# A change to a kernel

A Trainium2 kernel in Tile for eight cores. Each change is traced through the code before it is run; then its result is given, and at the end why.

## The inputs

From the reference program:

~~~python
kernel_name = 'mk_hybrid_d1_jaxref_r8_8b538b'
~~~

The reference program's inputs, by name, type and shape, before any split over the cores:

~~~text
L0_attn_a_x: bfloat16 [2, 1024, 128]
L0_attn_a_Wq: bfloat16 [128, 128]
L0_attn_a_Wk: bfloat16 [128, 128]
L0_attn_a_Wv: bfloat16 [128, 128]
L0_attn_a_Wo: bfloat16 [128, 128]
L0_attn_a_bo: bfloat16 [128]
L0_attn_b_Wq: bfloat16 [128, 128]
L0_attn_b_bq: bfloat16 [128]
L0_attn_b_Wk: bfloat16 [128, 128]
L0_attn_b_bk: bfloat16 [128]
L0_attn_b_Wv: bfloat16 [128, 128]
L0_attn_b_bv: bfloat16 [128]
L0_attn_b_Wo: bfloat16 [128, 128]
L0_attn_b_bo: bfloat16 [128]
L0_attn_b_gamma: bfloat16 [128]
L0_attn_b_beta: bfloat16 [128]
L0_ffn_router_w: bfloat16 [128, 8]
L0_ffn_router_b: bfloat16 [8]
L0_ffn_w1: bfloat16 [8, 128, 1024]
L0_ffn_w2: bfloat16 [8, 512, 128]
~~~

## The kernel

This version passes the check below. Parts that the changes do not touch are left out, as marked.

~~~python
import numpy as np
import concourse.bass as bass
from concourse import mybir
BF = mybir.dt.bfloat16
F32 = mybir.dt.float32
ACT = mybir.ActivationFunctionType
ALU = mybir.AluOpType
AX = mybir.AxisListType
ENG = mybir.EngineType
GROUPS = [list(range(8))]
P = 128
LNEXP = "natural_log_exp_and_others"
ISQ = float(1.0 / np.sqrt(8.0))
SHIFT = 1.15
C_ID, C_CAUSAL, C_SUB, C_C8, C_C448, C_E64, C_THR, C_TH3, C_IND, C_SEL, C_PW, C_SLOT, C_N = 0, 128, 256, 260, 268, 276, 284, 308, 332, 348, 364, 367, 373
def input_shard_spec():
    return {"L0_attn_a_x": ("core_a", None, None)}
def _const_table():
    k = np.arange(P)
    t = np.zeros((P, C_N), np.float32)
    t[:, C_ID:C_ID + 128] = np.eye(P)
    t[:, C_CAUSAL:C_CAUSAL + 128] = k[:, None] <= k[None, :]
# ... lines 23 to 29 left out
    t[:, C_THR:C_THR + 24] = np.tile(64.0 * np.arange(1, 4), 8)
    t[:, C_TH3:C_TH3 + 24] = np.repeat(np.arange(3), 8)
    t[:, C_IND:C_IND + 16] = k[:, None] // 8 == np.arange(16)[None, :]
    t[:, C_SLOT:C_SLOT + 6] = k[:, None] + 128 * np.arange(6)
    t[:, C_PW:C_PW + 3] = 8.0 ** np.arange(3)
    for g in range(4):
# ... lines 36 to 38 left out
def _core_table():
    t = np.zeros((4, P, 3), np.float32)
    c = np.arange(P) // 32
    for j in range(4):
        t[j, :, 0] = c < j
        t[j, :, 1] = -(c >= j).astype(np.float32)
        t[j, :, 2] = -256.0 * (4 - j) + 1e-5
    return t.reshape(4 * P, 3)
def kernel(tc, ins, outs):
    with tc.manual_schedule(engines={ENG.PE, ENG.Activation, ENG.DVE, ENG.Pool, ENG.SP}):
        _kernel(tc, ins, outs)
def _kernel(tc, ins, outs):
# ... lines 51 to 53 left out
    V, S, T, G = nc.vector, nc.scalar, nc.tensor, nc.gpsimd
    D = nc.sync
    const_d = nc.inline_tensor(_const_table())
    core_d = nc.inline_tensor(_core_table())
    with tc.sbuf_pool(name="w", bufs=1) as w, tc.sbuf_pool(name="act", bufs=1) as a, tc.sbuf_pool(name="rot", bufs=5) as rot, tc.sbuf_pool(name="rotu", bufs=9) as rotu:
        warm = w.tile([P, 512], BF, name="warm")
        V.memset(warm[:], 0.0)
        x_sb = w.tile([P, 8, P], BF, name="x_sb")
# ... lines 62 to 64 left out
        xo_sb = w.tile([P, 2, P], BF, name="xo_sb")
        D.dma_start(out=xo_sb[:], in_=x[0, bass.ds(jj * 256, 256), :].rearrange("(b p) c -> p b c", p=P))
        wa = w.tile([P, 4, P], BF, name="wa")
        cst = w.tile([P, C_N], F32, name="cst")
        S.dma_start(out=cst[:], in_=const_d[:, :])
        for i, n in ((0, "Wq"), (1, "Wk"), (3, "Wo"), (2, "Wv")):
            S.dma_start(out=wa[:, i, :], in_=ins["L0_attn_a_" + n][:, :])
        S.preload_act_table_set(LNEXP)
        ct = w.tile([P, 3], F32, name="ct")
        D.dma_start(out=ct[:], in_=core_d[bass.ds(jj * 128, 128), :])
        xr_sb = w.tile([P, 2, P], BF, name="xr_sb")
        D.dma_start(out=xr_sb[:], in_=x[0, bass.ds(jj * 256, 256), :].rearrange("(p b) c -> p b c", b=2))
        def bcast_row(name, key, n):
            t = w.tile([P, n], BF, name=name)
            D.dma_start(out=t[:], in_=ins[key][:].rearrange("(o n) -> o n", o=1).broadcast_to([P, n]))
            return t
        bo_a = bcast_row("bo_a", "L0_attn_a_bo", P)
        rw = w.tile([P, 8], BF, name="rw")
        D.dma_start(out=rw[:], in_=ins["L0_ffn_router_w"][:, :])
        rb = bcast_row("rb", "L0_ffn_router_b", 8)
        w1 = w.tile([P, 8, 1024], BF, name="w1")
        w2 = w.tile([P, 8, 4, P], BF, name="w2")
        w1o = [w.tile([P, 1024], BF, name="w1o%d" % q) for q in range(3)]
        w2o = [w.tile([P, 4, P], BF, name="w2o%d" % q) for q in range(3)]
# ... lines 89 to 91 left out
        wb = w.tile([P, 4, P], BF, name="wb")
        for i, n in enumerate(("Wq", "Wk", "Wv", "Wo")):
            D.dma_start(out=wb[:, i, :], in_=ins["L0_attn_b_" + n][:, :])
        bqr = w.tile([1, 4, 3, 32], BF, name="bqr")
        one_b = w.tile([1, 256], BF, name="one_b")
        bqc = w.tile([P, 1], BF, name="bqc")
# ... lines 98 to 100 left out
        bv = w.tile([P, 1], BF, name="bv")
# ... lines 102 to 104 left out
        bet = bcast_row("bet", "L0_attn_b_beta", P)
        ident = cst[:, C_ID:C_ID + 128]
        causal = cst[:, C_CAUSAL:C_CAUSAL + 128]
        sub = cst[:, C_SUB:C_SUB + 4]
# ... lines 109 to 113 left out
        eps = w.tile([P, 1], F32, name="eps")
        V.memset(eps[:], 1e-5)
        ones32 = w.tile([P, P], F32, name="ones32")
        V.memset(ones32[:], 1.0)
        at = a.tile([P, 2, 256], F32, name="at")
        V.memset(at[:, 1, 0:128], 0.0)
        xm = a.tile([P, 8, 129], F32, name="xm")
        V.memset(xm[:, :, 128:129], 1.0)
        ones_b = w.tile([P, 256], BF, name="ones_b")
        G.memset(ones_b[:], 1.0)
        ones24 = w.tile([P, 24], F32, name="ones24")
        G.memset(ones24[:], 1.0)
        scan = [a.tile([P, 25], F32, name="scan%d" % i) for i in range(2)]
        for i in range(2):
            G.memset(scan[i][:, 0:1], 0.0)
        kst = w.tile([P, 4, 1024], BF, name="kst")
        vst = w.tile([P, 8, 16, 17], BF, name="vst")
        slot_id = w.tile([P, 704], mybir.dt.float16, name="slot_id")
        G.iota(slot_id[:], pattern=[[1, 704]], base=0, channel_multiplier=0, allow_small_or_imprecise_dtypes=True)
        ident_b = w.tile([P, P], BF, name="ident_b")
        G.tensor_copy(ident_b[:], ident)
        ident_h = w.tile([P, P], mybir.dt.float16, name="ident_h")
        oh_z = {t: a.tile([P, 3, 8], BF, name="oh_" + t) for t in "123"}
        for t in "123":
            G.memset(oh_z[t][:, 0, :], 0.0)
        def warm_pe(ps, n):
            for _ in range(n):
                T.matmul(ps, warm[:, 0:128], warm[:, 0:ps.shape[-1]], start=True, stop=True)
        def rstd(var, tag, nb, scale=1.0, a=a):
            lnv = a.tile([P, nb], F32, name="lnv_" + tag)
            r = a.tile([P, nb], F32, name="r_" + tag)
            S.activation(lnv[:], var, ACT.Ln, bias=eps[:], scale=scale)
            S.activation(r[:], lnv[:], ACT.Exp, scale=-0.5)
            return r
        def stats2(srcs, tag):
            st = a.tile([P, 2, 6], F32, name="st_" + tag)
            mv = a.tile([P, 2, 2], F32, name="mv_" + tag)
            for b in range(2):
                V.bn_stats(st[:, b, :], srcs[b])
            for b in range(2):
                V.bn_aggr(mv[:, b, :], st[:, b, :])
            return mv
        def ln_apply(dst, src, mv, r, b):
            V.tensor_scalar(dst, src, mv[:, b, 0:1], r[:, b:b + 1], ALU.subtract, ALU.mult)
        rw32 = w.tile([P, 8], F32, name="rw32")
        csum = w.tile([P, 8], F32, name="csum")
        with tc.psum_pool(name="psA", bufs=1) as pa:
            wps = pa.tile([P, 512], F32, name="wps")
            warm_pe(wps, 8)
            st8 = a.tile([P, 8, 6], F32, name="st8")
            mean = a.tile([P, 8], F32, name="mean8")
            dm = a.tile([P, 8], F32, name="dm8")
            var = a.tile([P, 8], F32, name="var8")
# ... lines 167 to 171 left out
            V.scalar_tensor_tensor(dm[:], dm[:], 32.0, dm[:], ALU.mult, ALU.mult)
            V.tensor_scalar(mean[:], mean[:], 0.5, None, ALU.mult)
            V.tensor_tensor(var[:], var[:], dm[:], ALU.add)
            r8 = rstd(var[:], "x", 8, 1.0 / 128)
            mvo = stats2([xo_sb[:, 0, :], xo_sb[:, 1, :]], "o")
            a_ps = pa.tile([P, P], F32, name="a_ps")
            b_ps = pa.tile([P, P], F32, name="b_ps")
            ab = w.tile([P, 2, P], F32, name="ab")
            T.matmul(a_ps[:], wa[:, 0, :], wa[:, 1, :], start=True, stop=True)
            S.activation(ab[:, 0, :], a_ps[:], ACT.Copy, scale=0.01)
            ro = rstd(mvo[:, :, 1], "o", 2)
            tp = pa.tile([P, P], BF, name="woT_ps", tag="s_ps")
            T.transpose(tp[:], wa[:, 3, :], ident_b[:])
            woT = w.tile([P, P], BF, name="woT")
            warm_pe(wps[:], 3)
            wr = a.tile([P, 8], F32, name="wr8")
            V.tensor_scalar(wr[:], r8[:], ct[:, 0:1], None, ALU.mult)
            wn = a.tile([P, 8], F32, name="wn8")
            V.scalar_tensor_tensor(wn[:], mean[:], -1.0, wr[:], ALU.mult, ALU.mult)
            xon = a.tile([P, 2, P], F32, name="xon")
            def xon_part(q):
                V.tensor_scalar(xon[:, q, :], xo_sb[:, q, :], mvo[:, q, 0:1], ro[:, q:q + 1], ALU.subtract, ALU.mult)
            def xm_part(b):
                if b == 7:
                    G.tensor_scalar(xm[:, b, 0:128], x_sb[:, b, :], wr[:, b:b + 1], wn[:, b:b + 1], ALU.mult, ALU.add)
                elif b in (2, 5):
                    S.activation(xm[:, b, 0:128], x_sb[:, b, :], ACT.Identity, scale=wr[:, b:b + 1], bias=wn[:, b:b + 1])
                else:
                    V.tensor_scalar(xm[:, b, 0:128], x_sb[:, b, :], wr[:, b:b + 1], wn[:, b:b + 1], ALU.mult, ALU.add)
            m_ps = pa.tile([P, 129], F32, name="m_ps")
            def m_mm(b):
                T.matmul(m_ps[:], xm[:, b, 0:128], xm[:, b, :], start=(b == 0), stop=(b == 5))
            ur = a.tile([P, 8], F32, name="ur8")
            un = a.tile([P, 8], F32, name="un8")
            uh = a.tile([P, 2, 8], BF, name="uh8")
            uns = a.tile([P, 1], F32, name="uns")
            def s_mm(k):
                for b in range(8):
                    T.matmul(s_ps[:], x_sb[:, b, :], uh[:, k, b:b + 1], start=(k == 0 and b == 0), stop=False)
            s_ps = pa.tile([P, 1], F32, name="s_ps", tag="wps")
            G.tensor_scalar(ur[:], r8[:], ct[:, 1:2], None, ALU.mult)
            G.tensor_copy(uh[:, 0, :], ur[:])
            G.tensor_tensor(un[:], mean[:], ur[:], ALU.mult)
# ... lines 215 to 229 left out
            xoT_ps = pa.tile([P, 256], F32, name="xoT_ps")
            for b in range(2):
                T.transpose(xoT_ps[:, b * P:(b + 1) * P], xon[:, b, :], ident)
            T.matmul(b_ps[:], wa[:, 2, :], woT[:], start=True, stop=True)
            xoT = a.tile([P, 256], F32, name="xoT")
# ... lines 235 to 239 left out
            g_ps = pa.tile([P, 256], F32, name="g_ps")
            T.matmul(g_ps[:], ab[:, 0, :], xoT[:], start=True, stop=True)
            gT = a.tile([P, 256], F32, name="gT")
            S.copy(gT[:], g_ps[:])
            xv_ps = pa.tile([P, 2, P], F32, name="xv_ps")
# ... lines 245 to 248 left out
            xv = a.tile([P, 2, 129], F32, name="xv")
            G.memset(xv[:, :, 128:129], 1.0)
            S.copy(xv[:, :, 0:128], xv_ps[:])
            m_sb = a.tile([P, 129], F32, name="m_sb")
            S.copy(m_sb[:], m_ps[:])
            at_ps = [pa.tile([P, 256], F32, name="at_ps%d" % k, tag=("xoT_ps", "g_ps")[k]) for k in range(2)]
# ... lines 255 to 257 left out
            mb = a.tile([P, 129], F32, name="mb")
# ... lines 259 to 262 left out
            s_mm(1)
            T.matmul(s_ps[:], ones32[:], uns[:], start=False, stop=True)
            s_sb = a.tile([P, 1], F32, name="s_sb")
            V.tensor_copy(s_sb[:], s_ps[:])
            mb_ps = pa.tile([P, P], F32, name="mb_ps", tag="a_ps")
            T.matmul(mb_ps[:], m_sb[:, 0:128], ab[:, 1, :], start=True, stop=True)
            S.copy(mb[:, 0:128], mb_ps[:])
            y_ps = [pa.tile([P, 129], F32, name="y_ps%d" % b, tag=("b_ps", "xv_ps")[b]) for b in range(2)]
            for b in range(2):
                for k in range(2):
                    T.matmul(y_ps[b][:], at[:, k, b::2], xv[:, k, :], start=(k == 0), stop=False)
                T.matmul(y_ps[b][:, 0:128], s_sb[:].broadcast_to([P, P]), ab[:, 1, :], start=False, stop=False)
                T.matmul(y_ps[b][:], gT[:, b::2], mb[:], start=False, stop=True)
            cs_ps = pa.tile([P, 8], F32, name="cs_ps", tag="s_ps")
            T.matmul(cs_ps[:], ones32[:], rw32[:], start=True, stop=True)
            S.copy(csum[:], cs_ps[:])
            xob = a.tile([P, 2, P], F32, name="xob")
            for b in range(2):
                G.tensor_tensor(xob[:, b, :], xr_sb[:, b, :], bo_a[:], ALU.add)
            den = a.tile([P, 2], F32, name="den")
            x1 = a.tile([P, 2, P], F32, name="x1")
            st_x1 = a.tile([P, 2, 6], F32, name="st_x1")
            for b in range(2):
                V.tensor_scalar(den[:, b:b + 1], y_ps[b][:, 128:129], ct[:, 2:3], None, ALU.add)
                V.reciprocal(den[:, b:b + 1], den[:, b:b + 1])
                if b == 1:
                    V.bn_stats(st_x1[:, 0, :], x1[:, 0, :])
                V.scalar_tensor_tensor(x1[:, b, :], y_ps[b][:, 0:128], den[:, b:b + 1], xob[:, b, :], ALU.mult, ALU.add)
        ind_b = w.tile([P, 16], BF, name="ind_b")
        wqk = w.tile([P, 2, 4, 3, 32], BF, name="wqk")
        upper_b = w.tile([P, P], BF, name="upper_b")
        e64_b = w.tile([P, 4, 8], BF, name="e64_b")
        wo32 = w.tile([P, P], F32, name="wo32")
        sel_b = w.tile([16, 16], BF, name="sel_b")
        sub_b = w.tile([P, 4], BF, name="sub_b")
        wk2 = w.tile([P, P], F32, name="wk2")
        wkh = w.tile([P, 16], F32, name="wkh")
        fb = {}
        def early_consts():
            G.tensor_tensor(upper_b[:], causal, ident, ALU.subtract)
            G.tensor_copy(ident_h[:], ident)
            G.memset(e64_b[:, 0:2, :], 0.0)
            for k in range(2):
                G.tensor_scalar(e64_b[:, 2 + k, :], cst[:, C_E64:C_E64 + 8], 1.0 / 128, None, ALU.mult)
        def late_consts():
            for k in range(3):
                G.tensor_copy(wqk[:, 0, :, k, :], wb[:, 0, :].rearrange("p (g i) -> p g i", g=4))
                G.tensor_copy(wqk[:, 1, :, k, :], wb[:, 1, :].rearrange("p (g i) -> p g i", g=4))
            G.tensor_copy(bqs[:], bqc[:])
            G.tensor_copy(wo32[:], wb[:, 3, :])
            G.tensor_copy(sel_b[:], cst[0:16, C_SEL:C_SEL + 16])
        bob = a.tile([P, P], F32, name="bob")
        bqs = w.tile([P, 1], F32, name="bqs")
        G.memset(one_b[:], 1.0)
        def weight_consts(pf):
            ps = pf.tile([P, 149], F32, name="wc_ps", tag="b4")
            T.matmul(ps[:, 5:21], ones32[:], wkh[:], start=True, stop=True)
            T.matmul(ps[:, 21:149], bv[:].broadcast_to([P, P]), wb[:, 3, :], start=True, stop=True)
            return ps
        def weight_consts_evac(ps):
            V.scalar_tensor_tensor(ind_b[:], ps[:, 5:21], SHIFT * SHIFT, cst[:, C_IND:C_IND + 16], ALU.mult, ALU.mult)
            V.tensor_tensor(bob[:], ps[:, 21:149], bo_b[:], ALU.add)
        def ffn(xin, tag, hl, res, a=a, last=None, st=None):
            nk = 2 if hl else 1
            sc = scan[0 if hl else 1]
            with tc.psum_pool(name="psF" + tag, bufs=1, reuse_waits="tile") as pf, tc.psum_pool(name="psG" + tag, bufs=3, reuse_waits="tile") as pg:
                wps = pf.tile([P, 512], F32, name="wps", tag="b2")
                t_ps = [pf.tile([P, P], F32, name="t_ps%d" % b, tag=("b0", "b4")[b]) for b in range(2)]
                lg_ps = pf.tile([P, 2, 8], F32, name="lg_ps", tag="b1")
                rt_ps = pf.tile([P, 5, 8], F32, name="rt_ps", tag="b3")
                tT = a.tile([P, 2, P], F32, name="tT_" + tag)
                mv = a.tile([P, 2, 2], F32, name="mv_" + tag)
                for b in range(2):
                    T.transpose(t_ps[b][:], xin[b], ident)
                    S.copy(tT[:, b, :], t_ps[b][:])
                for b in range(2):
                    T.matmul(lg_ps[:, b, :], tT[:, b, :], rw32[:], start=True, stop=True)
                warm_pe(wps[:], 8)
                for b in range(2):
                    if b == 0 and st is not None:
                        continue
                    if st is None:
                        st = a.tile([P, 2, 6], F32, name="st_" + tag)
                    V.bn_stats(st[:, b, :], xin[b])
                for b in range(2):
                    V.bn_aggr(mv[:, b, :], st[:, b, :])
                r = rstd(mv[:, :, 1], tag, 2, a=a)
                lt = a.tile([P, 2, 8], F32, name="lt_" + tag)
                ng = a.tile([P, 2, 8], F32, name="ng_" + tag)
                mn = a.tile([P, 2], F32, name="mn_" + tag)
                key = a.tile([P, 2, 8], F32, name="key_" + tag)
                km = a.tile([P, 2], F32, name="km_" + tag)
                ohp = oh_z[tag]
                oh = ohp[:, 1:3, :]
                nmr = a.tile([P, 2], F32, name="nmr_" + tag)
                for b in range(2):
                    V.scalar_tensor_tensor(lt[:, b, :], csum[:], mv[:, b, 0:1], lg_ps[:, b, :], ALU.mult, ALU.subtract)
                for b in range(2):
                    V.scalar_tensor_tensor(ng[:, b, :], lt[:, b, :], r[:, b:b + 1], rb[:], ALU.mult, ALU.subtract)
                V.scalar_tensor_tensor(nmr[:], mv[:, :, 0], -1.0, r[:], ALU.mult, ALU.mult)
                xnf = a.tile([P, 2, P], F32, name="xnf_" + tag)
                xh = a.tile([P, nk, 2, P], BF, name="xh_" + tag)
                for b in range(2):
                    if hl:
                        S.activation(xnf[:, b, :], xin[b], ACT.Identity, scale=r[:, b:b + 1], bias=nmr[:, b:b + 1])
                        G.tensor_copy(xh[:, 0, b, :], xnf[:, b, :])
                        G.tensor_tensor(xh[:, 1, b, :], xnf[:, b, :], xh[:, 0, b, :], ALU.subtract)
                    else:
                        S.activation(xh[:, 0, b, :], xin[b], ACT.Identity, scale=r[:, b:b + 1], bias=nmr[:, b:b + 1])
                V.tensor_reduce(mn[:], ng[:], AX.X, ALU.min)
                for b in range(2):
                    V.scalar_tensor_tensor(key[:, b, :], ng[:, b, :], mn[:, b:b + 1], c8, ALU.is_equal, ALU.mult)
                V.tensor_reduce(km[:], key[:], AX.X, ALU.max)
                V.tensor_tensor(oh, key[:], km[:].unsqueeze(2).broadcast_to([P, 2, 8]), ALU.is_equal)
                ex = a.tile([P, 2, 8], F32, name="ex_" + tag)
                prob = a.tile([P, 2], F32, name="prob_" + tag)
                for b in range(2):
                    S.activation(ex[:, b, :], ng[:, b, :], ACT.Exp, scale=-1.0, bias=mn[:, b:b + 1], accum_out=prob[:, b:b + 1])
                S.preload_act_table(ACT.Silu)
                one = ones_b[:, 0:128]
                for b in range(2):
                    T.matmul(rt_ps[:, 0, :], one, oh[:, b, :], start=(b == 0), stop=(b == 1))
                twice = lambda t: t.unsqueeze(1).broadcast_to([P, 2, 2, 8])
                T.matmul(rt_ps[:, 1:5, :], one, e64_b[:], start=True, stop=False)
                T.matmul(rt_ps[:, 1:5, :], one, twice(ohp[:, 0:2, :]), start=False, stop=False)
                T.matmul(rt_ps[:, 1:5, :], upper_b[:], twice(oh), start=False, stop=True)
                warm_pe(wps[:], 5)
                ov = a.tile([P, 8, 3], F32, name="ov_" + tag)
                dd = a.tile([P, 8], F32, name="dd_" + tag)
                ohg = a.tile([P, 2, 8], F32, name="ohg_" + tag)
                pa_ = a.tile([P, 2, 8], F32, name="pa_" + tag)
                pb_ = a.tile([P, 2, 8], F32, name="pb_" + tag)
                sa = a.tile([P, 2], F32, name="sa_" + tag)
                sb = a.tile([P, 2], F32, name="sb_" + tag)
                disp = a.tile([P, 2, 704], BF, name="disp_" + tag)
                oc = a.tile([1, 3, 8], F32, name="oc_" + tag)
                oe = a.tile([1, 3], F32, name="oe_" + tag)
                op = a.tile([1, 3], F32, name="op_" + tag)
                oi = a.tile([1, 1], mybir.dt.int32, name="oi_" + tag)
                slot = a.tile([P, 2], mybir.dt.float16, name="slot_" + tag)
                def disp_part(b, lo, hi):
                    V.tensor_scalar(disp[:, b, lo:hi], slot_id[:, lo:hi], sb[:, b:b + 1], sa[:, b:b + 1], ALU.subtract, ALU.is_equal)
                V.tensor_tensor(ov[:], rt_ps[:, 0, :].unsqueeze(2).broadcast_to([P, 8, 3]), thr.rearrange("p (a b) -> p a b", a=8), ALU.is_gt)
                V.scalar_tensor_tensor(ohg[:], rt_ps[:, 1:3, :], 64.0, oh, ALU.is_ge, ALU.mult)
                V.tensor_tensor_scan(sc[:, 1:25], ones24[:], ov[:].rearrange("p a b -> p (a b)"), 0.0, ALU.mult, ALU.add)
                V.tensor_tensor(pa_[:], oh, rt_ps[:, 3:5, :], ALU.mult)
                V.scalar_tensor_tensor(dd[:], sc[:, 0:22:3], 64.0, c448, ALU.mult, ALU.add)
                V.tensor_tensor(oc[:], sc[0:1, 3:25:3].unsqueeze(1).broadcast_to([1, 3, 8]), th3[0:1].rearrange("p (a b) -> p a b", a=3), ALU.is_le)
                V.tensor_reduce(sa[:], pa_[:], AX.X, ALU.add)
                for b in range(2):
                    V.scalar_tensor_tensor(pb_[:, b, :], ohg[:, b, :], 1.0, dd[:], ALU.mult, ALU.mult, accum_out=sb[:, b:b + 1])
                V.tensor_reduce(oe[:], oc[:], AX.X, ALU.add)
                disp_part(0, 0, 256)
                V.scalar_tensor_tensor(op[:], oe[:], 7.0, cst[0:1, C_PW:C_PW + 3], ALU.min, ALU.mult)
                disp_part(1, 0, 256)
                with nc.allow_low_precision(reason="small integers"):
                    V.tensor_reduce(oi[:], op[:], AX.X, ALU.add)
# ... lines 420 to 424 left out
                for q, reg in enumerate(regs):
                    D.dma_start(out=w1o[q][:], in_=ins["L0_ffn_w1"][bass.ds(reg, 1)].rearrange("a c f -> c (a f)"))
                for q, reg in enumerate(regs if hl else regs[:1]):
                    D.dma_start(out=w2o[q][:], in_=ins["L0_ffn_w2"][bass.ds(reg, 1)].rearrange("a (k p) d -> p (a k) d", p=P))
                xs = a.tile([P, nk, 704], BF, name="xs_" + tag)
                xa_ps = [[(pg if k else pf).tile([P, 256], F32, name="xa_ps%d%d" % (k, q), tag="h_ps" if k else ("b4", "b2")[q]) for q in range(2)] for k in range(nk)]
                xb_ps = pf.tile([P, nk, 192], F32, name="xb_ps", tag="b3")
                for q in range(2):
                    for k in range(nk):
                        for b in range(2):
                            T.matmul(xa_ps[k][q][:], xh[:, k, b, :], disp[:, b, q * 256:(q + 1) * 256], start=(b == 0), stop=(b == 1))
                for q in range(2):
                    if hl:
                        S.copy(xs[:, 0, q * 256:(q + 1) * 256], xa_ps[0][q][:])
                        V.tensor_copy(xs[:, 1, q * 256:(q + 1) * 256], xa_ps[1][q][:])
                    elif q == 0:
                        S.copy(xs[:, 0, 0:256], xa_ps[0][0][:])
                    else:
                        V.tensor_copy(xs[:, 0, 256:512], xa_ps[0][1][:])
                def dispatch_overflow():
                    for k in range(nk):
                        for b in range(2):
                            T.matmul(xb_ps[:, k, :], xh[:, k, b, :], disp[:, b, 512:704], start=(b == 0), stop=(b == 1))
                    V.tensor_copy(xs[:, :, 512:704], xb_ps[:])
                dT = a.tile([P, 6, 2, P], BF, name="dT_" + tag)
                slots = a.tile([P, 2, P], mybir.dt.float16, name="slots_" + tag)
                sl_ps = pf.tile([P, 2, P], F32, name="sl_ps", tag="b0")
                def make_dT():
                    for b in range(2):
                        T.matmul(sl_ps[:, b, :], slot[:, b:b + 1].broadcast_to([P, P]), ident_h[:], start=True, stop=True)
                    S.copy(slots[:], sl_ps[:])
                    for c in range(6 if hl else 4):
                        G.tensor_scalar(dT[:, c, :, :], slots[:], cst[:, C_SLOT + c:C_SLOT + c + 1], None, ALU.is_equal)
                ovr = []
                if not hl:
                    pk_ = V.value_load(oi[0:1, 0:1], min_val=0, max_val=511)
                    ovr.extend(V.snap((pk_ >> (3 * i)) & 7) for i in range(3))
                def copy_w2(q):
                    V.tensor_copy(w2o[q][:], w2[:, bass.ds(ovr[q], 1), :, :].rearrange("p a b c -> p (a b) c"))
                yA_ps = {}
                u_of = {}
                def up_mm(j):
                    h_ps = pg.tile([P, 8, 64], F32, name="h_ps", tag="h_ps")
                    xsl = xs[:, :, j * 64:(j + 1) * 64]
                    for ch in range(8):
                        wt = w1[:, j, ch * P:(ch + 1) * P] if j < 8 else w1o[j - 8][:, ch * P:(ch + 1) * P]
                        for k in range(nk):
                            T.matmul(h_ps[:, ch, :], wt, xsl[:, k, :], start=(k == 0), stop=(k == nk - 1))
                    return h_ps
                u32_of = {}
                def up_act(j, h_ps):
                    si = rot.tile([P, 256], F32, name="si")
                    S.activation(si[:], h_ps[:, 0:4, :].rearrange("p a b -> p (a b)"), ACT.Silu)
                    u_of[j] = rotu.tile([P, nk, 256], BF, name="u%d" % nk)
                    gg = h_ps[:, 4:8, :].rearrange("p a b -> p (a b)")
                    if hl:
                        u32_of[j] = rot.tile([P, 256], F32, name="u32")
                        V.tensor_tensor(u32_of[j][:], si[:], gg, ALU.mult)
                    else:
                        V.tensor_tensor(u_of[j][:, 0, :], si[:], gg, ALU.mult)
                def split(j):
                    if hl:
                        S.copy(u_of[j][:, 0, :], u32_of[j][:])
                        V.tensor_tensor(u_of[j][:, 1, :], u32_of[j][:], u_of[j][:, 0, :], ALU.subtract)
                def down(c):
                    js = (2 * c, 2 * c + 1) if c < 5 else (10,)
                    yA_ps[c] = pf.tile([P, P], F32, name="yA_ps%d" % c, tag=("b2", "b0", "b1", "b3", "b2", "b0")[c])
                    for ch in range(4):
                        for k in range(nk):
                            for j in js:
                                wt = w2[:, j, ch, :] if j < 8 else w2o[j - 8][:, ch, :]
                                T.matmul(yA_ps[c][64 * (j % 2):64 * (j % 2) + 64, :], u_of[j][:, k, ch * 64:(ch + 1) * 64], wt,
                                         start=(ch == 0 and k == 0), stop=(ch == 3 and k == nk - 1))
                ys = a.tile([P, nk, 6, P], BF, name="ys_" + tag)
                def evac(c):
                    n = P if c < 5 else 64
                    S.copy(ys[0:n, 0, c, :], yA_ps[c][0:n, :])
                    if hl:
                        V.tensor_tensor(ys[0:n, 1, c, :], yA_ps[c][0:n, :], ys[0:n, 0, c, :], ALU.subtract)
                o_ps = []
                def combine(cs, first, last):
                    if first:
                        o_ps.extend((pg.tile([P, P], F32, name="o_ps0", tag="h_ps"), pf.tile([P, P], F32, name="o_ps1", tag="b4")) if not hl
                                    else (pg.tile([P, P], F32, name="o_ps0", tag="h_ps"), pf.tile([P, P], F32, name="o_ps1", tag="b1")))
                    for b in range(2):
                        n = 0
                        for c in cs:
                            rows = P if c < 5 else 64
                            for k in range(nk):
                                T.matmul(o_ps[b][:], dT[0:rows, c, b, :], ys[0:rows, k, c, :], start=(first and n == 0), stop=(last and n == nk * len(cs) - 1))
                                n += 1
                prev = None
                for j in range(11):
                    if j == 8 and not hl:
                        down(2)
                    h = up_mm(j)
                    up_act(j, h)
                    if prev is not None:
                        split(prev)
                    prev = j
                    if not hl and j in (6, 7):
                        copy_w2(j - 5)
                    if not hl and j in (3, 4):
                        V.tensor_scalar(dT[:, j + 1, :, :], slots[:], cst[:, C_SLOT + j + 1:C_SLOT + j + 2], None, ALU.is_equal)
                    if j == 1:
                        make_dT()
                        dispatch_overflow()
                        if hl:
                            late_consts()
                            G.memset(vst[:, :, :, 16:17], 1.0)
                    elif j == 4:
                        V.reciprocal(prob[:], prob[:])
                        if hl:
                            V.tensor_tensor(wk2[:], wb[:, 1, :], wb[:, 1, :], ALU.mult)
                    elif j == 5:
                        if hl:
                            V.tensor_reduce(wkh[:], wk2[:].rearrange("p (h d) -> p h d", h=16), AX.X, ALU.add)
                    elif j == 9 and hl:
                        wc = weight_consts(pf)
                    lag = 6 if hl else 4
                    if j >= lag and j % 2 == 0 and (hl or j < 8):
                        down((j - lag) // 2)
                    if not hl and j == 10:
                        down(3)
                    if j >= lag + 2 and j % 2 == 0:
                        evac((j - lag - 2) // 2)
                    if not hl and j == 10:
                        combine((0, 1), True, False)
                        evac(3)
                split(prev)
                if hl:
                    down(3)
                    evac(2)
                down(4)
                if hl:
                    evac(3)
                    combine((0, 1, 2), True, False)
                evac(4)
                down(5)
                if not hl:
                    combine((2,), False, False)
                combine((3,), False, False)
                evac(5)
                if hl:
                    weight_consts_evac(wc)
                S.preload_act_table_set(LNEXP)
                combine((4,), False, False)
                combine((5,), False, True)
                if hl:
                    warm_pe(pf.tile([P, 512], F32, name="wps2", tag="b2")[:], 6)
                if last is not None:
                    last()
                for b in range(2):
                    V.scalar_tensor_tensor(res[b], o_ps[b][:], prob[:, b:b + 1], xin[b], ALU.mult, ALU.add)
        early_consts()
        def tail(a, ctxn, cT_ps, o_ps, x3, wps, check=None):
            cT = a.tile([P, 2, P], F32, name="cT")
            st = a.tile([P, 2, 6], F32, name="st_Y")
            mv = a.tile([P, 2, 2], F32, name="mv_Y")
            lnv = a.tile([P, 2], F32, name="lnv_Y")
            r = a.tile([P, 2], F32, name="r_Y")
            x3g = a.tile([P, 2, P], F32, name="x3g")
            for b in range(2):
                T.matmul(o_ps[b], ident, xnb[:, b, :], start=True, stop=False)
            for b in range(2):
                T.transpose(cT_ps[b], ctxn[:, b, :], ident)
                S.copy(cT[:, b, :], cT_ps[b])
            for b in range(2):
                T.matmul(o_ps[b], cT[:, b, :], wo32[:], start=False, stop=True)
            for b in range(2):
                V.bn_stats(st[:, b, :], o_ps[b])
            for b in range(2):
                V.bn_aggr(mv[:, b, :], st[:, b, :])
            if check is not None:
                check()
            warm_pe(wps[:].rearrange("p a b -> p (a b)"), 6)
            S.activation(lnv[:], mv[:, :, 1], ACT.Ln, bias=eps[:])
            S.activation(r[:], lnv[:], ACT.Exp, scale=-0.5)
            for b in range(2):
                V.scalar_tensor_tensor(x3g[:, b, :], o_ps[b], mv[:, b, 0:1], gam[:], ALU.subtract, ALU.mult)
            for b in range(2):
                V.scalar_tensor_tensor(x3[:, b, :], x3g[:, b, :], r[:, b:b + 1], x2b[:, b, :], ALU.mult, ALU.add)
        x2 = a.tile([P, 2, P], F32, name="x2")
        ffn([x1[:, b, :] for b in range(2)], "1", True, [x2[:, b, :] for b in range(2)], st=st_x1)
        G.memset(kst[96:100, :, :], 1.0)
        ag = [a.tile([P, 8, 256], BF, name="ag%d" % k) for k in range(2)]
        qst = w.tile([P, 4, 4, 256], BF, name="qst")
        xn3 = a.tile([P, 2, P], F32, name="xn3")
        xT3 = [a.tile([P, 256], BF, name="xT3_%d" % k) for k in range(2)]
        x3 = a.tile([P, 2, P], F32, name="x3")
        okz = a.tile([P, 2, 16], F32, name="okz")
        okm = a.tile([P, 1], F32, name="okm")
        oki = a.tile([1, 1], mybir.dt.int32, name="oki")
        ctxn = a.tile([P, 2, P], F32, name="ctxn")
        xnb = a.tile([P, 2, P], F32, name="xnb")
        x2b = a.tile([P, 2, P], F32, name="x2b")
        rz = a.tile([P, 2, 16], F32, name="rz")
        with tc.psum_pool(name="psC", bufs=1, reuse_waits="tile") as psc, tc.sbuf_pool(name="pt", bufs=12) as ppt:
            def q_mask(g, s, eng):
                eng.tensor_scalar(qst[0:100, g, s, :], qrep[0:100, g, :], sub[0:100, s:s + 1], None, ALU.mult)
            def bank(name, tag, shape):
                return psc.tile(shape, F32, name=name, tag=tag)
            kps = []
            def k0_mm(i, ks=(0, 1)):
                for k in ks:
                    T.matmul(kps[i][0:96, :], wqk[:, 1, 0, :, :].rearrange("p a b -> p (a b)"),
                             ag[k][:, bass.ds(avT + i, 1), :].rearrange("p a b -> p (a b)"), start=(k == 0), stop=(k == 1))
            def k0_hi(i, copy):
                copy(kst[0:96, 0, i * 256:(i + 1) * 256], kps[i][0:96, :])
            def k0_lo(i, c0=0, c1=256):
                kk = kst[64:96, 0, i * 256 + c0:i * 256 + c1]
                V.tensor_tensor(kk, kps[i][64:96, c0:c1], kk, ALU.subtract)
# ... lines 637 to 639 left out
            def score(n, pool, tag):
                u0 = sum(sizes[:n])
                m = sizes[n]
                s_ps = pool.tile([P, m if n < 2 else 3, 512], F32, name="s_ps", tag=tag)
                pt = ppt.tile([P, 3, 512], BF, name="pt")
                for i in range(m):
                    u = units[u0 + i]
                    g, pr, kb = u // 16, u // 8 % 2, u % 8
                    T.matmul(s_ps[:, i, :], kst[0:100, g, kb * P:(kb + 1) * P],
                             qst[0:100, g, 2 * pr:2 * pr + 2, :].rearrange("p a b -> p (a b)"), start=True, stop=True)
                    where[u] = pt[:, i, :]
                return lambda: S.activation(pt[:, 0:m, :], s_ps[:, 0:m, :], ACT.Exp, scale=ISQ)
            with tc.psum_pool(name="psQ", bufs=1) as pq:
                mv = stats2([x2[:, 0, :], x2[:, 1, :]], "B")
                r = rstd(mv[:, :, 1], "B", 2)
                q_of = [pq.tile([P, 256], F32, name="q%d_ps" % g)[:] for g in range(3)]
                wps = pq.tile([P, 1, 512], F32, name="nq_ps", tag="s0")[:, 0, :]
                n_ps = wps[:, 0:256]
                kB = bank("k0_ps2", "B", [P, 2, 256])
                tq = pq.tile([P, 2, 512], F32, name="tq_ps", tag="s1")
                t_ps = tq[:, 0, 0:256]
                q_of.append(kB[:, 1, :])
                qf_ps = bank("qf_ps", "A", [P, 256])[:]
                warm_pe(wps, 2)
                for b in range(2):
                    ln_apply(xn3[:, b, :], x2[:, b, :], mv, r, b)
                    T.transpose(t_ps[:, b * P:(b + 1) * P], xn3[:, b, :], ident)
                for g in range(4):
                    T.matmul(q_of[g][0:96], bqr[0:1, g, :, :].rearrange("p a b -> p (a b)"), one_b[:], start=True, stop=False)
                with tc.collective(replica_groups=GROUPS, shared_outs=[ag[0][:], ag[1][:]], sems=2) as cc:
                    S.copy(xT3[0][:], t_ps)
# ... lines 671 to 676 left out
                qsq = a.tile([P, 256], BF, name="qsq")
                S.activation(qsq[:], qf_ps, ACT.Square, bias=bqs[:])
                def q_mm(g):
                    for k in range(2):
                        T.matmul(q_of[g][0:96], wqk[:, 0, g, :, :].rearrange("p a b -> p (a b)"), xT3[k][:], start=False, stop=(k == 1))
                q_mm(0)
                T.matmul(n_ps[0:16, :], ind_b[:], qsq[:], start=True, stop=True)
                for g in range(1, 4):
                    q_mm(g)
                lnc = a.tile([16, 256], F32, name="lnc")
                cc_b = a.tile([16, 256], BF, name="cc_b")
                S.activation(lnc[:], n_ps[0:16, :], ACT.Ln, bias=eps[0:16, :])
                S.activation(cc_b[:], lnc[:], ACT.Exp, scale=0.5)
                qrep = a.tile([P, 4, 256], BF, name="qrep")
                kA = bank("k0_ps0", "A", [P, 256])
# ... lines 692 to 694 left out
                def q_hi(g):
                    S.copy(qrep[0:100, g, :], q_of[g][0:100])
                def q_lo(g):
                    V.tensor_tensor(qrep[32:64, g, :], q_of[g][32:64], qrep[32:64, g, :], ALU.subtract)
# ... lines 699 to 706 left out
                k0_mm(0, (0,))
                warm_pe(wps, 2)
                k0_mm(0, (1,))
                k0_mm(1)
                k0_mm(2)
                warm_pe(wps, 1)
                k0_hi(0, S.copy)
                k0_hi(1, S.copy)
# ... lines 715 to 725 left out
                for g in range(4):
                    for s in range(4):
                        if g or s > 1:
                            q_mask(g, s, G)
                for b in range(2):
                    G.tensor_tensor(xnb[:, b, :], xn3[:, b, :], bob[:], ALU.add)
                    G.tensor_tensor(x2b[:, b, :], x2[:, b, :], bet[:], ALU.add)
            with tc.psum_pool(name="psS", bufs=2, reuse_waits="tile") as pss:
                k_cur = [None]
                def k_mm(g, i, ks=(0, 1)):
                    if ks[0] == 0:
                        k_cur[0] = bank("kg_ps", "B", [P, 512])
                    k_ps = k_cur[0]
                    for k in ks:
                        T.matmul(k_ps[0:96, :], wqk[:, 1, g, :, :].rearrange("p a b -> p (a b)"), ag[k][:, bass.ds(avT + 2 * i, 2), :],
                                 start=(k == 0), stop=(k == 1))
                    if ks[-1] == 0:
                        return
                    kk = kst[:, g, i * 512:(i + 1) * 512]
                    V.tensor_copy(kk[0:96], k_ps[0:96, :])
                    V.tensor_tensor(kk[64:96], k_ps[64:96, :], kk[64:96], ALU.subtract)
                def v_mm(half):
                    v_ps = bank("v_ps", "A", [P, 4, P])
                    for q in range(4):
                        kb = half * 4 + q
                        o = (kb % 2) * P
                        for k in range(2):
                            T.matmul(v_ps[:, q, :], ag[k][:, bass.ds(avT + kb // 2, 1), o:o + P].rearrange("p a b -> p (a b)"), wb[:, 2, :],
                                     start=(k == 0), stop=(k == 1))
                    ks = slice(half * 4, half * 4 + 4)
                    vp = v_ps[:].rearrange("p q (h d) -> p q h d", h=16)
                    V.tensor_copy(vst[:, ks, :, 0:8], vp)
                    V.tensor_tensor(vst[:, ks, :, 8:16], vp, vst[:, ks, :, 0:8], ALU.subtract)
                c_of = {}
                def pv(pair, s, qb, k0=0, k1=8, opened=False):
                    h = 2 * pair + s
                    for kb in range(k0, k1):
                        T.matmul(c_of[h, qb], where[8 * pair + kb][:, s * 256 + qb * P:s * 256 + (qb + 1) * P],
                                 vst[:, kb, h, :], start=(kb == 0 and not opened), stop=(kb == 7 and (not opened or s + qb == 2)))
                def ctx_part(cs, h0):
                    n = cs[0].shape[1]
                    hs = slice(h0, h0 + n)
                    cx = [rot.tile([P, 8, 8], F32, name="cx") for qb in range(2)]
                    for qb in range(2):
                        V.tensor_scalar(rz[:, qb, hs], cs[qb][:, :, 16], 1e-30, None, ALU.max)
                        V.tensor_reduce(cx[qb][:, 0:n, :], cs[qb][:, :, 0:16].rearrange("p h (t d) -> p h d t", t=2), AX.X, ALU.add)
                    V.reciprocal(rz[:, :, hs], rz[:, :, hs])
                    for qb in range(2):
                        V.tensor_tensor(ctxn[:, qb, :].rearrange("p (h d) -> p h d", h=16)[:, hs, :], cx[qb][:, 0:n, :],
                                        rz[:, qb, hs].unsqueeze(2).broadcast_to([P, n, 8]), ALU.mult)
                def c_bank(name, tag, qbs, h0, n):
                    t = bank(name, tag, [P, len(qbs), n, 17])
                    for i, qb in enumerate(qbs):
                        for h in range(n):
                            c_of[h0 + h, qb] = t[:, i, h, :]
                    return t
# ... lines 782 to 814 left out
                cl3 = clb[:, 0:68].rearrange("p (h d) -> p h d", h=4)
                warm_pe(clb[:], 2)
                T.matmul(clb[:, 0:68], warm[:, 0:P], warm[:, 0:68], start=True, stop=False)
                for s in range(2):
                    for qb in range(2):
# ... lines 820 to 824 left out
                rl = a.tile([P, 2, 2], F32, name="rl")
                cxl = a.tile([P, 4, 8], F32, name="cxl")
                V.tensor_scalar(rl[:].rearrange("p h q -> p (h q)"), cl3[:, :, 16], 1e-30, None, ALU.max)
                V.tensor_reduce(cxl[:], cl3[:, :, 0:16].rearrange("p h (t d) -> p h d t", t=2), AX.X, ALU.add)
                V.reciprocal(rl[:], rl[:])
# ... lines 830 to 832 left out
            with tc.psum_pool(name="psT", bufs=1, reuse_waits="tile") as pst:
                wps = pst.tile([P, 1, 512], F32, name="wpst")
                cT_ps = [pst.tile([P, 512], F32, name="cT_ps%d" % b)[:, 0:P] for b in range(2)]
                o_ps = [pst.tile([P, 512], F32, name="o_ps%d" % b)[:, 0:P] for b in range(2)]
                ok_ps = pst.tile([P, 512], F32, name="ok_ps")
                warm_pe(wps[:, 0, :], 1)
                V.tensor_scalar(okz[:], rz[:], 1e-30, None, ALU.is_ge)
                V.scalar_tensor_tensor(okz[:], rz[:], 9e29, okz[:], ALU.is_le, ALU.mult)
                V.tensor_reduce(okm[:], okz[:].rearrange("p a b -> p (a b)"), AX.X, ALU.min)
                def check():
                    okp = ok_ps[0:1, 0:1]
                    T.matmul(okp, okm[:], ones32[:, 0:1], start=True, stop=True)
                    V.tensor_copy(oki[:], okp)
                tail(a, ctxn, cT_ps, o_ps, x3, wps, check)
        xf = a.tile([P, 2, P], BF, name="xf")
        flag = []
        def load_ok():
            flag.append(nc.values_load(oki[0:1, 0:1], min_val=0, max_val=P))
        def attention_safe():
            with tc.sbuf_pool(name="safe", bufs=1) as a2, tc.sbuf_pool(name="safer", bufs=2) as r2:
                ctx2 = a2.tile([P, 2, P], F32, name="ctx2")
                x32 = a2.tile([P, 2, P], F32, name="x32")
                with tc.psum_pool(name="psX", bufs=2) as px:
                    for g in range(4):
                        for s in range(4):
                            for qb in range(2):
                                h = 4 * g + s
                                sx_ps = px.tile([P, 1024], F32, name="sx_ps")
# ... lines 861 to 863 left out
                                mxr = r2.tile([P, 1], F32, name="mxr")
                                V.tensor_reduce(mxr[:], sx_ps[:], AX.X, ALU.max)
                                V.tensor_scalar(mxr[:], mxr[:], -ISQ, None, ALU.mult)
                                pr_ = r2.tile([P, 1024], BF, name="pr")
                                S.activation(pr_[:], sx_ps[:], ACT.Exp, scale=ISQ, bias=mxr[:])
                                pt_ps = px.tile([P, 8, P], BF, name="ptx_ps")
                                for kb in range(8):
                                    T.transpose(pt_ps[:, kb, :], pr_[:, kb * P:(kb + 1) * P], ident_b[:])
                                ptr = r2.tile([P, 8, P], BF, name="ptr")
                                V.tensor_copy(ptr[:], pt_ps[:])
                                cx_ps = px.tile([P, 17], F32, name="cx_ps")
                                for kb in range(8):
                                    T.matmul(cx_ps[:], ptr[:, kb, :], vst[:, kb, h, :], start=(kb == 0), stop=(kb == 7))
                                rzr = r2.tile([P, 1], F32, name="rzr")
                                cxr = r2.tile([P, 8], F32, name="cxr")
                                V.reciprocal(rzr[:], cx_ps[:, 16:17])
                                V.tensor_reduce(cxr[:], cx_ps[:, 0:16].rearrange("p (t d) -> p d t", t=2), AX.X, ALU.add)
                                V.tensor_scalar(ctx2[:, qb, h * 8:h * 8 + 8], cxr[:], rzr[:], None, ALU.mult)
                with tc.psum_pool(name="psY", bufs=1) as py:
                    tail(a2, ctx2, [py.tile([P, P], F32, name="cX_ps%d" % b)[:] for b in range(2)], [py.tile([P, P], F32, name="oX_ps%d" % b)[:] for b in range(2)],
                         x32, py.tile([P, 1, 512], F32, name="wX_ps"))
                ffn([x32[:, b, :] for b in range(2)], "3", False, [xf[:, b, :] for b in range(2)], a=a2)
        ffn([x3[:, b, :] for b in range(2)], "2", False, [xf[:, b, :] for b in range(2)], last=load_ok)
        with tc.If(flag[0] < P):
            attention_safe()
        fin = a.tile([P, 8, 256], BF, name="fin")
# ... lines 890 to 898 left out
~~~

## The check

Each version is built for the chip and then run in the instruction-level simulator with its race detector on. The run must end, and the outputs must be finite and agree with the reference within bounds. A version can fail by a data race, a semaphore race, a deadlock, NaN or inf, wrong values, a read of memory that it has not written, or a refusal by the build. The simulator fills memory that was never written with NaN and refuses most reads of bytes that still belong to an earlier tile. Tile gives a tile its slot at its first write; tiles of one tag take their slots in the order in which the code first writes them, while other ready work may be reordered; a deadlock over slots is found when the kernel is built.

## Change 1, to the kernel above

~~~diff
--- before.py
+++ after.py
@@ -379,6 +379,9 @@
                 for b in range(2):
                     S.activation(ex[:, b, :], ng[:, b, :], ACT.Exp, scale=-1.0, bias=mn[:, b:b + 1], accum_out=prob[:, b:b + 1])
                 S.preload_act_table(ACT.Silu)
+                if not hl:
+                    xp = a.tile([P, P], F32, name="xp_" + tag)
+                    G.tensor_scalar(xp[:], xin[1], prob[:, 1:2], None, ALU.mult)
                 one = ones_b[:, 0:128]
                 for b in range(2):
                     T.matmul(rt_ps[:, 0, :], one, oh[:, b, :], start=(b == 0), stop=(b == 1))
@@ -386,7 +389,10 @@
                 T.matmul(rt_ps[:, 1:5, :], one, e64_b[:], start=True, stop=False)
                 T.matmul(rt_ps[:, 1:5, :], one, twice(ohp[:, 0:2, :]), start=False, stop=False)
                 T.matmul(rt_ps[:, 1:5, :], upper_b[:], twice(oh), start=False, stop=True)
-                warm_pe(wps[:], 5)
+                warm_pe(wps[:], 5 if hl else 4)
+                if not hl:
+                    o1_ps = pf.tile([P, P], F32, name="o_ps1", tag="b4")
+                    T.matmul(o1_ps[:], ident, xp[:], start=True, stop=False)
                 ov = a.tile([P, 8, 3], F32, name="ov_" + tag)
                 dd = a.tile([P, 8], F32, name="dd_" + tag)
                 ohg = a.tile([P, 2, 8], F32, name="ohg_" + tag)
@@ -504,14 +510,14 @@
                 o_ps = []
                 def combine(cs, first, last):
                     if first:
-                        o_ps.extend((pg.tile([P, P], F32, name="o_ps0", tag="h_ps"), pf.tile([P, P], F32, name="o_ps1", tag="b4")) if not hl
+                        o_ps.extend((pg.tile([P, P], F32, name="o_ps0", tag="h_ps"), o1_ps) if not hl
                                     else (pg.tile([P, P], F32, name="o_ps0", tag="h_ps"), pf.tile([P, P], F32, name="o_ps1", tag="b1")))
                     for b in range(2):
                         n = 0
                         for c in cs:
                             rows = P if c < 5 else 64
                             for k in range(nk):
-                                T.matmul(o_ps[b][:], dT[0:rows, c, b, :], ys[0:rows, k, c, :], start=(first and n == 0), stop=(last and n == nk * len(cs) - 1))
+                                T.matmul(o_ps[b][:], dT[0:rows, c, b, :], ys[0:rows, k, c, :], start=(first and n == 0 and (hl or b == 0)), stop=(last and n == nk * len(cs) - 1))
                                 n += 1
                 prev = None
                 for j in range(11):
@@ -567,15 +573,18 @@
                 evac(5)
                 if hl:
                     weight_consts_evac(wc)
-                S.preload_act_table_set(LNEXP)
+                if hl:
+                    S.preload_act_table_set(LNEXP)
                 combine((4,), False, False)
                 combine((5,), False, True)
                 if hl:
                     warm_pe(pf.tile([P, 512], F32, name="wps2", tag="b2")[:], 6)
                 if last is not None:
                     last()
-                for b in range(2):
+                for b in range(2 if hl else 1):
                     V.scalar_tensor_tensor(res[b], o_ps[b][:], prob[:, b:b + 1], xin[b], ALU.mult, ALU.add)
+                if not hl:
+                    S.activation(res[1], o_ps[1][:], ACT.Copy, scale=prob[:, 1:2])
         early_consts()
         def tail(a, ctxn, cT_ps, o_ps, x3, wps, check=None):
             cT = a.tile([P, 2, P], F32, name="cT")
~~~

### Trace

1. The hunks in order.
 - Hunk 1: when `hl` is false, a new SBUF tile `xp` [128,128] F32 is written by Pool from `xin[1]` and `prob[:, 1:2]`.
 - Hunk 2: the warm-up count becomes 4 when `hl` is false. A PSUM tile `o1_ps` (pool `pf`, tag `b4`) gets a matmul of `ident` and `xp` with `start=True, stop=False`.
 - Hunk 3: `combine` takes `o1_ps` instead of a fresh `b4` tile, and the b=1 chain no longer starts with `start=True`.
 - Hunk 4: `S.preload_act_table_set(LNEXP)` stays only for `hl`. For the calls without `hl`, `res[1]` now comes from an Activation Copy of `o_ps[1]` scaled by `prob[:, 1:2]`.

2. `xp` and its operands. Is every byte written before Pool reads it? `prob[:, b:b + 1]` is the `accum_out` of the Exp activation for b = 0 and 1, which stands two statements earlier. `xin[1]` is `x3[:, 1, :]` for tag "2" and `x32[:, 1, :]` for tag "3", both written by `tail`. All three operands are in SBUF, so the rule that GpSimd cannot touch PSUM is kept. The later `V.reciprocal(prob[:], prob[:])` at j = 4 overwrites `prob`; its dependency on Pool's earlier read is a tracked write-after-read through the tile's access history. The read therefore gets the raw exponential sum.

3. The arithmetic. Does the factor cancel? The group holds `ident.T @ xp`, which is xin·sum, plus the combined expert output y. After j = 4, `prob` holds 1/sum. The final Copy yields (xin·sum + y)/sum = xin + y/sum, which is what the removed `scalar_tensor_tensor` gave for b = 1. The mathematics agrees up to rounding.

4. The accumulate flags. The first matmul on `o1_ps` has `start=True`, covering all 128 columns and all 128 partitions. `combine((0, 1), True, False)` then uses `start=(first and n == 0 and (hl or b == 0))`, which is False for b = 1, so it adds. The last part, `combine((5,), False, True)`, closes with `stop`. By the Trainium skill's PSUM page, only another `first_mm` in the same bank and quadrants could clear the bits. That makes the owner of the bank under tag `b4` the next question.

5. The tag `b4` in `pf`, which has `bufs=1`: who writes it, in code order, with `hl` false and `nk` = 1?
 - First: `t_ps[1]`, by `tag=("b0", "b4")[b]`, written by the transpose for b = 1. Its last reader is `S.copy(tT[:, b, :], t_ps[b][:])`.
 - Second, new: `o1_ps`, written by `T.matmul(o1_ps[:], ident, xp[:], start=True, stop=False)`.
 - Third: `xa_ps[0][0]`, by `tag="h_ps" if k else ("b4", "b2")[q]` with k = 0 and q = 0, written by the dispatch matmul for q = 0.
 - Before the change the order was `t_ps[1]`, `xa_ps[0][0]`, then `o_ps1` at j = 10. The change moves the output tile ahead of the dispatch tile.
 - `wc_ps`, also on `b4`, is created only under `hl`, so it plays no part.

6. When does `o1_ps` give back the slot? Its accessors are the ident matmul, the b = 1 matmuls of all five `combine` calls, and `S.activation(res[1], o_ps[1][:], ...)` at the end. A release depends on all accessors, so it comes after that activation. With one slot, the first write of `xa_ps[0][0]` must wait for it.

7. Does the last access of `o1_ps` need `xa_ps[0][0]`? The chain runs as follows.
 - `S.copy(xs[:, 0, 0:256], xa_ps[0][0][:])` is the only writer of `xs` columns 0 to 255.
 - `up_mm(0)` reads `xsl = xs[:, :, 0:64]`; trips j = 0 to 3 use those 256 columns.
 - `up_act(j, h)` makes `u_of[j]`, and `down(0)` takes j = 0 and 1 into `yA_ps[0]`.
 - `evac(0)` writes `ys[:, 0, 0, :]`, and `combine((0, 1), True, False)` multiplies it into `o_ps[1]`, which is `o1_ps`.
 - The final activation follows `combine((5,), False, True)`.
 So `xa_ps[0][0]` waits for the release of `o1_ps`, and that release waits for data that passes through `xa_ps[0][0]`.

8. Could reordering or another bank break the ring? Tiles of one tag are first written in code order, so `xa_ps[0][0]` cannot go before `o1_ps`; the PE stream also has the ident matmul earlier. `bufs=1` leaves no second slot for `b4`. `reuse_waits="tile"` appears on the pool; whichever granularity it selects, it cannot drop the need for the old tile to be finished, since the b = 1 accumulation needs the bank's contents from the ident matmul to the end. The lines left out after the `oi` reduction stand before the `xs` allocation, but the tag expression for `xa_ps` is printed and unchanged. The ring is closed on the printed lines.

9. The remaining places. With `hl` true, the warm count, the `combine` flags, the preload and the final loop are the same as before, so call "1" is unaffected. Without the preload, the Copy at the end follows Silu; the ScalarE page says cheap functions such as copy are in every set, and later loads are placed before each activation needing one. The Copy reads PSUM and writes SBUF, both open to ScalarE. `xp` adds 512 bytes per partition in `a`, a small growth. None of these adds an earlier fault.

10. Ranking. The cycle over the single `b4` slot exists in both calls without `hl`, "2" and "3", and does not depend on timing or data. A deadlock over slots is found when the kernel is built, before any value could be compared. The forecast is a deadlock: `xa_ps[0][0]` waits for `o1_ps`, whose last accumulation waits for the tokens dispatched through `xa_ps[0][0]`.

Verdict before the run: it deadlocks (chance of passing: 2 in 100).

### Result

The version deadlocked.

~~~text
concourse.bass_interp.DeadlockException: Deadlock detected!
Tile xa_ps00_1764 (needed by I-1767, InstMatmult from kernel.py::441) is waiting for a slot of tag 'b4' of pool 'psF2' (bufs=1); all of that tag's slots are held by o_ps1_1718.
If the tiles on a line above must be live at the same time, raise bufs= for their tag or give some of them another tag.
Core 0, ins I-1768, InstMatmult from kernel.py::441 deadlocked waiting for instruction I-1767, InstMatmult from kernel.py::441 to start in instruction I-1768
Core 0, ins I-1769, InstMatmult from kernel.py::441 deadlocked waiting for instruction I-1768, InstMatmult from kernel.py::441 to start in instruction I-1769
Core 0, ins I-1771, InstTensorCopy from kernel.py::447 deadlocked waiting for instruction I-1768, InstMatmult from kernel.py::441 to complete in instruction I-1771
Core 0, ins I-1772, InstTensorCopy from kernel.py::449 deadlocked waiting for instruction I-1770, InstMatmult from kernel.py::441 to complete in instruction I-1772
Core 0, ins I-1777, InstTensorLoad from kernel.py::466 deadlocked waiting for instruction I-1772, InstTensorCopy from kernel.py::449 to start in instruction I-1777
Core 0, ins I-1779, InstRegisterAlu from kernel.py::466 deadlocked waiting for instruction I-1777, InstTensorLoad from kernel.py::466 to start in instruction I-1779
Core 0, ins I-1781, InstRegisterAlu from kernel.py::466 deadlocked waiting for instruction I-1779, InstRegisterAlu from kernel.py::466 to start in instruction I-1781
Core 0, ins I-1783, InstRegisterAlu from kernel.py::466 deadlocked waiting for instructi
~~~

## Trying a fix

Steps 5 to 7 found it: in `psF2`, `xa_ps00_1764` (I-1767) waits for the one `b4` slot, held by `o_ps1_1718`. A repair must give the early seed a bank that nothing needs before the end; moving the dispatch tile to `b1` keeps the seed early.

~~~diff
--- before.py
+++ after.py
@@ -434,5 +434,5 @@
                     D.dma_start(out=w2o[q][:], in_=ins["L0_ffn_w2"][bass.ds(reg, 1)].rearrange("a (k p) d -> p (a k) d", p=P))
                 xs = a.tile([P, nk, 704], BF, name="xs_" + tag)
-                xa_ps = [[(pg if k else pf).tile([P, 256], F32, name="xa_ps%d%d" % (k, q), tag="h_ps" if k else ("b4", "b2")[q]) for q in range(2)] for k in range(nk)]
+                xa_ps = [[(pg if k else pf).tile([P, 256], F32, name="xa_ps%d%d" % (k, q), tag="h_ps" if k else ("b4" if hl else "b1", "b2")[q]) for q in range(2)] for k in range(nk)]
                 xb_ps = pf.tile([P, nk, 192], F32, name="xb_ps", tag="b3")
                 for q in range(2):
~~~

Without `hl`, `b1` now carries `lg_ps`, `xa_ps00`, then `yA_ps2`. The `lt` operations free the first before dispatch, and the copy into `xs` frees the second before `down(2)` at j = 8. `o1_ps` alone follows `t_ps1` on `b4`. The count stays at five `pf` banks and three `pg` banks. The remaining risks are left-out lines, the room for `xp`, and the dropped preload around the conditional; none shows a fault. Chance of passing: 88 in 100.

The patched version passed the check.

The pass confirms that the slot cycle is gone with the seed still early; the patched version was not run on a chip. The patch cures the fault and gives up no part of the change: the reads of `lg_ps` already preceded the dispatch, and the copy into `xs` already preceded `down(2)`, which first writes `yA_ps2`. "A repair must give the early seed a bank" is too strong: seeding on `b4` after that copy also breaks the cycle.

## Why change 1 failed

The deciding rule, stated with the check, is that a tile takes its slot at its first write, in code order within a tag; it returns the slot only after its last access. Before the change, `o_ps1` was first written at j = 10, behind the dispatch tile on `b4`, so its slot held up nothing that it needed itself.

On a chip. The build stops while the instructions are being ordered, so no program exists and nothing reaches a chip.

The trace in hindsight. Steps 5 to 7 decided it: the order on `b4`, the long life of `o1_ps`, and the path from `xa_ps[0][0]` back into `o1_ps`. The forecast of a deadlock holds, but one sentence of step 4 is too strong: besides a `first_mm` matmul, the Trainium skill's PSUM page says that a PE transpose of 1- or 2-byte elements also clears the bank's bits. No such transpose is printed in `ffn`, so the deadlock does not turn on it. The result settles the doubt in step 8: `reuse_waits="tile"` did not break the ring. The patched version keeps `xp`, the early matmul, the scaled Copy and the dropped preload, so the check accepts those parts together; no run tested one of them alone. The message shows the wait on `b4` for `psF2` only, and its list is cut off; the way back to `o1_ps` is read from the printed code. The same lines build the call tagged "3", and the patch covers both calls.

To carry over. When a tile's first write moves earlier or its last access moves later, list its tag's tiles by first write, and check that no tile that must wait for its slot has to be written before that last access can run, whether through data or through the order on an engine.
